# A change to a kernel

A Trainium2 kernel in raw Bass. Each change is traced through the code before it is run; then its result is given, and at the end why.

## The inputs

From the reference program:

~~~python
kernel_name = 'mk_adj_resnorm_d2_adj_r2_2effc1'
_drawn_inputs = setup_inputs
def setup_inputs(seed: int=0):
    np.random.seed(seed)
    _w = jnp.asarray
    def _rec_inputs():
        import jax
        import jax.numpy as jnp
        _gk = jax.random.key(seed)
        x = -0.000929 + 1 * jax.random.normal(jax.random.fold_in(_gk, 1), (8192, 64), jnp.float32)
        _w = (1.0 + jnp.arange(8192, dtype=jnp.float32)) ** (-0.5)
        _w = _w / _w.mean()
        _pij = jnp.clip(0.00195312 * _w[:, None] * _w[None, :], 0.0, 1.0)
        _a = jax.random.uniform(jax.random.fold_in(_gk, 2), (8192, 8192)) < _pij
        _a = jnp.logical_or(_a, jnp.eye(8192, dtype=bool))
        _af = _a.astype(jnp.float32)
        _af = _af * jax.random.uniform(jax.random.fold_in(_gk, 3), (8192, 8192), jnp.float32, 0.05, 1)
        adj = _af
        return (x, adj)
    x, adj = _rec_inputs()
    def _L0_gnn_setup():
        import jax, jax.numpy as jnp
        import numpy as np
        P_DROP = 0.1
        key = jax.random.key(seed)
        k1, k2, k3 = jax.random.split(key, 3)
        N, D = (8192, 64)
        x = jax.random.normal(k1, (N, D), dtype=jnp.float32)
        adj = jax.random.uniform(k2, (N, N), dtype=jnp.float32)
        u = jax.random.uniform(k3, (N, D), dtype=jnp.float32)
        return {'x': x, 'adj': adj, 'u': u}
    _L0_gnn_all = _L0_gnn_setup()
    _L0_gnn_in = {k: v for k, v in _L0_gnn_all.items() if k in ('u',)}
    del _L0_gnn_all
    def _L1_gnn_setup():
        import jax, jax.numpy as jnp
        import numpy as np
        N, D_IN, D_OUT = (8192, 64, 64)
        AVG_DEG = 32.0
        L2_EPS = 1e-12
        key = jax.random.key(seed)
        kx, ka, kw, kb = jax.random.split(key, 4)
        X = jax.random.normal(kx, (N, D_IN), dtype=jnp.float32)
        adj = (jax.random.uniform(ka, (N, N)) < AVG_DEG / N).astype(jnp.float32)
        bound = 1.0 / np.sqrt(2 * D_IN)
        W = jax.random.uniform(kw, (2 * D_IN, D_OUT), dtype=jnp.float32, minval=-bound, maxval=bound)
        b = jax.random.uniform(kb, (D_OUT,), dtype=jnp.float32, minval=-bound, maxval=bound)
        return {'X': X, 'adj': adj, 'W': W, 'b': b}
    _L1_gnn_all = _L1_gnn_setup()
    _L1_gnn_in = {k: v for k, v in _L1_gnn_all.items() if k in ('W', 'b')}
    del _L1_gnn_all
    return {'x': x, 'adj': adj, 'L0_gnn_u': _L0_gnn_in['u'], 'L1_gnn_W': _L1_gnn_in['W'], 'L1_gnn_b': _L1_gnn_in['b']}
def setup_inputs(seed=0):
    import zlib
    import numpy as np
    out = dict(_drawn_inputs(seed))
    spreads = {}
    factors = {'L1_gnn_b': 3.594}
    for name, (base, spread) in spreads.items():
        noise = np.random.default_rng([zlib.crc32(name.encode()), seed]).standard_normal(out[name].shape)
        drawn = base * np.exp(spread * noise) if base else spread * noise
        out[name] = jnp.asarray(drawn.astype(out[name].dtype))
    for name, factor in factors.items():
        out[name] = (out[name] * factor).astype(out[name].dtype)
    return out
~~~

## The kernel

This version passes the check below.

~~~python
from collections import namedtuple
from contextlib import ExitStack
import concourse.bass as bass
from concourse import mybir
N, D, P = 8192, 64, 128
BLK = 512
TPB = BLK // P
NB = N // BLK
P_DROP = 0.1
LN_EPS = 1e-5
L2_EPS = 1e-12
SLOTS = 18
KEPT = 12
DEFER = 13
AHEAD = 8
EARLY = 4
RUN = 2
CHUNKS = 4
STAGE = 4
SHORT = 1
XU_AFTER = (2, 4, 6)
UP_HALVES = {"U": (0, 1, 0, 1), "L": (0, 0, 0, 0), "CU": (1, 1, 1, 1), "C": ()}
Use = namedtuple("Use", "i j slot loads")
def keep_in_sbuf():
    def stay(i, j):
        return range(i, j + 1 if j < DEFER else NB)
    kept, live = set(), [0] * NB
    for i, j in sorted(((i, j) for i in range(NB) for j in range(i, NB)), key=lambda b: (len(stay(*b)), b)):
        if all(live[s] < KEPT for s in stay(i, j)):
            kept.add((i, j))
            for s in stay(i, j):
                live[s] += 1
    return kept
def spread(*lists):
    at = [((n - n % RUN + 0.5) / len(ls), m, x) for m, ls in enumerate(lists) for n, x in enumerate(ls)]
    return [x for _, _, x in sorted(at, key=lambda e: e[:2])]
def step_events(k):
    if k == 0:
        return [("U", j) for j in range(NB)]
    kept = keep_in_sbuf()
    wide = [("U", j) for j in range(k, NB) if (k, j) not in kept]
    band = [("U", j) for j in range(k, NB) if (k, j) in kept]
    low = [("L", j) for j in range(k - 1)]
    pairs = [("C", m, k - 1) for m in range((k + 1) // 2)][::-1] if k - 1 < DEFER else []
    if pairs and k % 2:
        pairs[0] = ("CU",) + pairs[0][1:] + ((band or wide).pop()[1],)
    free = spread(wide, low)
    head, rest = free[:AHEAD], free[AHEAD:]
    hot = [p for p in pairs if all(b in kept or b[0] == k for b in blocks_of(k, p))]
    cold = [p for p in pairs if p not in hot]
    return head + hot[:1] + spread(rest, cold, hot[1:]) + spread(band, [("L", k - 1)])
def closing_order():
    return [NB // 2 - 2, NB // 2 - 1] + list(range(NB // 2 - 3, -1, -1))
def blocks_of(k, ev):
    if ev[0] in "UL":
        return [(k, ev[1])]
    rows = [i for i in (2 * ev[1], 2 * ev[1] + 1) if i <= ev[2]]
    return [(i, ev[2]) for i in rows] + ([(k, ev[3])] if ev[0] == "CU" else [])
def closing_groups(m):
    return [[(i, j) for i in (2 * m, 2 * m + 1) if i <= j] for j in range(max(DEFER, 2 * m), NB)]
def plan():
    kept = keep_in_sbuf()
    groups = [blocks_of(k, ev) for k in range(NB) for ev in step_events(k)]
    groups += [g for m in closing_order() for g in closing_groups(m)]
    order = [b for g in groups for b in g]
    last = {b: n for n, b in enumerate(order)}
    free_at, sums_at, loads_in = [0] * SLOTS, [0] * SLOTS, [0] * SLOTS
    held, uses, loads, sums, met = {}, [], [], 0, set()
    for group in groups:
        begin = len(uses)
        for b in group:
            if b not in held:
                slot = min((s for s in range(SLOTS) if free_at[s] is not None and free_at[s] <= begin),
                           key=lambda s: (free_at[s], s))
                loads.append((b[0], b[1], slot, free_at[slot], sums_at[slot]))
                loads_in[slot] += 1
                free_at[slot] = None
                sums_at[slot] = 0
                held[b] = slot
            slot = held[b]
            if b not in met:
                met.add(b)
                sums += 1
                sums_at[slot] = sums
            uses.append(Use(b[0], b[1], slot, loads_in[slot]))
        for n, b in enumerate(group):
            if begin + n == last[b] or b not in kept:
                free_at[held.pop(b)] = begin + n + 1
    return uses, loads
def graph_layers_kernel(nc: bass.Bass, x: bass.AP, adj: bass.AP, u: bass.AP, w: bass.AP, b: bass.AP, out: bass.AP):
    fp32 = mybir.dt.float32
    ALU = mybir.AluOpType
    ACT = mybir.ActivationFunctionType
    AX = mybir.AxisListType
    PAIRS = NB // 2
    PT = 2 * TPB
    CT = N // P // CHUNKS
    uses, loads = plan()
    events = [step_events(k) for k in range(NB)]
    order = closing_order()
    step_end, group_end, n = [], [], 0
    for k in range(NB):
        for ev in events[k]:
            n += len(blocks_of(k, ev))
            if ev[0] in ("C", "CU"):
                group_end.append(n)
            if ev[0] != "C":
                end = n
        step_end.append(end)
    for m in order:
        n += sum(len(g) for g in closing_groups(m))
        group_end.append(n)
    with ExitStack() as ctx:
        def sb(name, shape):
            return ctx.enter_context(nc.sbuf_tensor(name, shape, fp32))
        def sem(name):
            return ctx.enter_context(nc.semaphore(name))
        adj_slots = sb("adj_slots", [P, SLOTS, TPB, BLK])
        feats = sb("feats", [P, N // P, 2 * D])
        agg2 = sb("agg2", [P, PAIRS, BLK])
        sums = sb("sums", [P, TPB, BLK])
        sums_folded = sb("sums_folded", [P, BLK])
        agg1 = sb("agg1", [P, BLK])
        stat = sb("stat", [P, 8, PT])
        rdeg = sb("rdeg", [P, N // P])
        ident = sb("ident", [P, P])
        ident_two = sb("ident_two", [P, D])
        ones = sb("ones", [P, 1])
        w_par = sb("w_par", [P, 2, 2 * D])
        bias = sb("bias", [P, D])
        psum = ctx.enter_context(nc.psum_tensor("psum", [P, 8, BLK], fp32))
        UP = [psum[:, 0, :], psum[:, 2, :]]
        LOW = [psum[D:2 * D, 1, :], psum[D:2 * D, 3, :]]
        COL = [psum[:, 4, :], psum[:, 5, :]]
        NAT = psum[:, 6, :]
        X1T = psum[:, 7, :]
        operands = [sums[:, 0:2, :], sums[:, 2:4, :]]
        work, squares = (sums_folded[:, n * TPB * D:(n + 1) * TPB * D].rearrange("p (t d) -> p t d", d=D)
                         for n in range(2))
        rows_work, rows_squares = (feats[:, n * PT:(n + 1) * PT, 0:D] for n in range(2))
        results = [agg2[:, m, :].rearrange("p (t d) -> p t d", d=D) for m in range(PAIRS)]
        x_stage = adj_slots[:, SLOTS - STAGE:SLOTS - STAGE // 2].rearrange("p s t n -> p (s t n)")
        u_stage = adj_slots[:, SLOTS - STAGE // 2:].rearrange("p s t n -> p (s t n)")
        slot_loaded = [sem(f"slot_loaded{s}") for s in range(SLOTS)]
        xu_loaded = [sem(f"xu_loaded{c}") for c in range(CHUNKS)]
        const_loaded = sem("const_loaded")
        masked = sem("masked")
        xd_ready = sem("xd_ready")
        consts_made = sem("consts_made")
        block_used = sem("block_used")
        summed = sem("summed")
        folded = sem("folded")
        up_out = sem("up_out")
        low_out = sem("low_out")
        nat_done = sem("nat_done")
        nat_read = sem("nat_read")
        ln_var = sem("ln_var")
        ln_std = sem("ln_std")
        x1_ready = sem("x1_ready")
        col_out = sem("col_out")
        x1t_done = sem("x1t_done")
        x1t_out = sem("x1t_out")
        z_done = sem("z_done")
        z_read = sem("z_read")
        agg_ready = sem("agg_ready")
        sq_ready = sem("sq_ready")
        norm_ready = sem("norm_ready")
        centred = sem("centred")
        squared = sem("squared")
        result_ready = sem("result_ready")
        stored = sem("stored")
        made = sem("made")
        dve_did = sem("dve_did")
        block = ctx.enter_context(nc.Block())
        @block.sync
        def _(sp):
            def load_xu(c):
                part = slice(c * CT * D, (c + 1) * CT * D)
                sp.dma_start(x_stage[:, part], x[:, part]).then_inc(xu_loaded[c], 16)
                sp.dma_start(u_stage[:, part], u[:, part]).then_inc(xu_loaded[c], 16)
            load_xu(0)
            staged = True
            for n, (i, j, slot, used, added) in enumerate(loads):
                if staged and slot >= SLOTS - STAGE:
                    sp.wait_ge(xd_ready, 2 * CHUNKS)
                    staged = False
                if used:
                    sp.wait_ge(block_used, used)
                if added:
                    sp.wait_ge(summed, added)
                sp.dma_start(adj_slots[:, slot], adj[i, j]).then_inc(slot_loaded[slot], 16)
                if n in XU_AFTER:
                    load_xu(1 + XU_AFTER.index(n))
                if n == 8:
                    for par in range(2):
                        own, agg = (1 - par) * D, par * D
                        sp.wait_ge(consts_made, 1)
                        sp.dma_start(w_par[agg:agg + D, par, 0:D], w[D:2 * D, :]).then_inc(const_loaded, 16)
                        sp.dma_start(w_par[own:own + D, par, 0:D], w[D:2 * D, :]).then_inc(const_loaded, 16)
                        sp.dma_start(w_par[own:own + D, par, D:2 * D], w[0:D, :]).then_inc(const_loaded, 16)
                    sp.dma_start(bias[:, :], b.partition_broadcast(P)).then_inc(const_loaded, 16)
        @block.gpsimd
        def _(pool):
            nc.gpsimd.memset(ident[:, :], 0.0).then_inc(made, 1)
            nc.gpsimd.memset(w_par[:, :, :], 0.0).then_inc(made, 1)
            nc.gpsimd.memset(ones[:, :], 1.0).then_inc(made, 1)
            nc.gpsimd.memset(agg2[0:D, 0, :], 0.0).then_inc(made, 1)
            pool.wait_ge(made, 4)
            nc.gpsimd.affine_select(out=ident[:, :], in_=ident[:, :], compare_op=ALU.not_equal, fill=1.0,
                                    base=0, pattern=[[-1, P]], channel_multiplier=1).then_inc(made, 1)
            pool.wait_ge(made, 5)
            nc.gpsimd.tensor_tensor(ident_two[:, :], ident[:, 0:D], ident[:, D:2 * D],
                                    ALU.add).then_inc(consts_made, 1)
        @block.scalar
        def _(act):
            for c in range(CHUNKS):
                tiles = slice(c * CT, (c + 1) * CT)
                part = slice(c * CT * D, (c + 1) * CT * D)
                act.wait_ge(masked, c + 1)
                nc.scalar.activation(feats[:, tiles, 0:D], u_stage[:, part].rearrange("p (t d) -> p t d", d=D),
                                     ACT.Copy, scale=1.0 / (1.0 - P_DROP)).then_inc(xd_ready, 1)
                nc.scalar.copy(feats[:, tiles, D:2 * D],
                               x_stage[:, part].rearrange("p (t d) -> p t d", d=D)).then_inc(xd_ready, 1)
            for k in range(NB):
                act.wait_ge(block_used, step_end[k])
                if k >= 1:
                    act.wait_ge(nat_done, k)
                nc.scalar.copy(agg1[:, :], UP[k % 2]).then_inc(up_out, 1)
                if k >= 1:
                    half = (k % 2) * D
                    nc.scalar.copy(agg2[half:half + D, k // 2, :], LOW[k % 2]).then_inc(low_out, 1)
                act.wait_ge(ln_var, k + 1)
                nc.scalar.activation(stat[:, 3, 0:TPB], stat[:, 2, 0:TPB], ACT.Sqrt).then_inc(ln_std, 1)
            def finish(q):
                act.wait_ge(sq_ready, 2 * q + 1)
                nc.scalar.activation(stat[:, 1, :], stat[:, 0, :], ACT.Sqrt).then_inc(norm_ready, 1)
                act.wait_ge(centred, q + 1)
                nc.scalar.activation(rows_squares, rows_work, ACT.Square).then_inc(squared, 1)
                act.wait_ge(sq_ready, 2 * q + 2)
                nc.scalar.activation(stat[:, 5, :], stat[:, 4, :], ACT.Sqrt).then_inc(norm_ready, 1)
                act.wait_ge(result_ready, q + 1)
                act.dma_start(out[:, order[q] * PT * D:(order[q] + 1) * PT * D],
                              agg2[:, order[q], :]).then_inc(stored, 16)
            for q, m in enumerate(order):
                act.wait_ge(x1t_done, q + 1)
                act.wait_ge(folded, NB)
                if q >= 2:
                    act.wait_ge(z_done, q - 1)
                nc.scalar.copy(operands[q % 2][D:2 * D, 0, :], X1T[D:2 * D, :]).then_inc(x1t_out, 1)
                nc.scalar.copy(operands[q % 2][0:D, 1, :], X1T[0:D, :]).then_inc(x1t_out, 1)
                if q >= 1:
                    finish(q - 1)
            finish(PAIRS - 1)
            act.wait_ge(stored, 16 * PAIRS)
        @block.vector
        def _(dve):
            did = [0]
            def then(ins):
                did[0] += 1
                ins.then_inc(dve_did, 1)
                dve.wait_ge(dve_did, did[0])
            def wide(a, t):
                return a.unsqueeze(2).to_broadcast([P, t, D])
            def mask(c):
                part = slice(c * CT * D, (c + 1) * CT * D)
                dve.wait_ge(xu_loaded[c], 32)
                nc.vector.scalar_tensor_tensor(out=u_stage[:, part], in0=u_stage[:, part], scalar=P_DROP,
                                               in1=x_stage[:, part], op0=ALU.is_ge,
                                               op1=ALU.mult).then_inc(masked, 1)
            use = iter(uses)
            added = [0]
            grouped = [0]
            opening = []
            def add_rows(v):
                dve.wait_ge(slot_loaded[v.slot], 16 * v.loads)
                if len(opening) < 2:
                    opening.append(v)
                if opening == [v]:
                    return
                blk = adj_slots[:, v.slot]
                if added[0]:
                    dve.wait_ge(summed, added[0])
                if opening[-1] == v:
                    if v.i >= 1:
                        dve.wait_ge(folded, v.i)
                    nc.vector.tensor_tensor(sums[:, :, :], adj_slots[:, opening[0].slot], blk,
                                            ALU.add).then_inc(summed, 2)
                    added[0] += 2
                else:
                    nc.vector.tensor_tensor(sums[:, :, :], sums[:, :, :], blk, ALU.add).then_inc(summed, 1)
                    added[0] += 1
            def fold_rows(k):
                opening.clear()
                dve.wait_ge(summed, added[0])
                then(nc.vector.tensor_tensor(sums[:, 0:2, :], sums[:, 0:2, :], sums[:, 2:4, :], ALU.add))
                if k >= 1:
                    dve.wait_ge(nat_done, k)
                    dve.wait_ge(x1_ready, k)
                nc.vector.tensor_tensor(sums_folded[:, :], sums[:, 0, :], sums[:, 1, :],
                                        ALU.add).then_inc(folded, 1)
            def centre_and_square(h, sq, total, t):
                then(nc.vector.tensor_reduce(total, h, AX.X, ALU.add))
                then(nc.vector.scalar_tensor_tensor(out=h, in0=wide(total, t), scalar=-1.0 / D, in1=h,
                                                    op0=ALU.mult, op1=ALU.add))
                then(nc.vector.tensor_tensor(sq, h, h, ALU.mult))
                then(nc.vector.tensor_reduce(total, sq, AX.X, ALU.add))
            def norm_rows(k):
                tiles = slice(k * TPB, (k + 1) * TPB)
                h = work
                agg = NAT[:, 0:TPB * D].rearrange("p (t d) -> p t d", d=D)
                dve.wait_ge(nat_done, k + 1)
                dve.wait_ge(xd_ready, 2 * CHUNKS)
                if k >= 1:
                    dve.wait_ge(x1_ready, k)
                then(nc.vector.tensor_tensor(h, agg, feats[:, tiles, D:2 * D], ALU.add))
                then(nc.vector.tensor_scalar(rdeg[:, tiles], NAT[:, TPB * D:TPB * D + TPB], 1.0, 1.0,
                                             ALU.add, ALU.max))
                nc.vector.reciprocal(rdeg[:, tiles], rdeg[:, tiles]).then_inc(nat_read, 1)
                centre_and_square(h, squares, stat[:, 0, 0:TPB], TPB)
                nc.vector.tensor_scalar(stat[:, 2, 0:TPB], stat[:, 0, 0:TPB], 1.0 / D, LN_EPS, ALU.mult,
                                        ALU.add).then_inc(ln_var, 1)
                dve.wait_ge(ln_std, k + 1)
                then(nc.vector.reciprocal(stat[:, 5, 0:TPB], stat[:, 3, 0:TPB]))
                nc.vector.tensor_tensor(feats[:, tiles, D:2 * D], h, wide(stat[:, 5, 0:TPB], TPB),
                                        ALU.mult).then_inc(x1_ready, 1)
            def add_column(m, j):
                g = grouped[0]
                top = 2 * D if 2 * m + 1 <= j else D
                row = min(j, 2 * m + 1)
                dve.wait_ge(block_used, group_end[g])
                if row >= 1:
                    dve.wait_ge(low_out, row)
                else:
                    dve.wait_ge(consts_made, 1)
                if g:
                    dve.wait_ge(col_out, g)
                nc.vector.tensor_tensor(agg2[0:top, m, :], COL[g % 2][0:top, :], agg2[0:top, m, :],
                                        ALU.add).then_inc(col_out, 1)
                grouped[0] += 1
            mask(0)
            for k in range(NB):
                for e, ev in enumerate(events[k]):
                    if e == EARLY and k >= 1:
                        norm_rows(k - 1)
                    if ev[0] in ("C", "CU"):
                        vs = [next(use) for _ in range(len(blocks_of(k, ev)))]
                        add_column(ev[1], ev[2])
                        if ev[0] == "CU":
                            add_rows(vs[-1])
                    else:
                        add_rows(next(use))
                    if k == 0 and e in XU_AFTER:
                        mask(1 + XU_AFTER.index(e))
                fold_rows(k)
            norm_rows(NB - 1)
            def normalise(q):
                m = order[q]
                tiles = slice(m * PT, (m + 1) * PT)
                z = psum[:, 2 * (q % 2):2 * (q % 2) + 2, :].rearrange("p r (c w) -> p (r c) w", w=2 * D)
                own = feats[:, tiles, D:2 * D]
                dve.wait_ge(z_done, q + 1)
                if q >= 1:
                    dve.wait_ge(result_ready, q)
                then(nc.vector.tensor_tensor(rows_work, z[:, :, 0:D], wide(rdeg[:, tiles], PT), ALU.mult))
                nc.vector.tensor_tensor(rows_work, z[:, :, D:2 * D], rows_work, ALU.add).then_inc(z_read, 1)
                dve.wait_ge(z_read, q + 1)
                then(nc.vector.tensor_tensor(rows_work, rows_work,
                                             bias[:, :].unsqueeze(1).to_broadcast([P, PT, D]), ALU.add))
                then(nc.vector.scalar_tensor_tensor(out=rows_squares, in0=rows_work, scalar=0.0,
                                                    in1=rows_work, op0=ALU.max, op1=ALU.mult))
                then(nc.vector.tensor_reduce(stat[:, 0, :], rows_squares, AX.X, ALU.add))
                nc.vector.tensor_scalar(stat[:, 0, :], stat[:, 0, :], L2_EPS * L2_EPS, None,
                                        ALU.max).then_inc(sq_ready, 1)
                dve.wait_ge(norm_ready, 2 * q + 1)
                then(nc.vector.reciprocal(stat[:, 2, :], stat[:, 1, :]))
                then(nc.vector.scalar_tensor_tensor(out=rows_work, in0=rows_work, scalar=0.0,
                                                    in1=wide(stat[:, 2, :], PT), op0=ALU.max, op1=ALU.mult))
                then(nc.vector.tensor_tensor(rows_work, rows_work, own, ALU.add))
                then(nc.vector.tensor_reduce(stat[:, 3, :], rows_work, AX.X, ALU.add))
                nc.vector.scalar_tensor_tensor(out=rows_work, in0=wide(stat[:, 3, :], PT), scalar=-1.0 / D,
                                               in1=rows_work, op0=ALU.mult, op1=ALU.add).then_inc(centred, 1)
            def finish(q):
                dve.wait_ge(squared, q + 1)
                then(nc.vector.tensor_reduce(stat[:, 3, :], rows_squares, AX.X, ALU.add))
                nc.vector.tensor_scalar(stat[:, 4, :], stat[:, 3, :], 1.0 / D, LN_EPS, ALU.mult,
                                        ALU.add).then_inc(sq_ready, 1)
                dve.wait_ge(norm_ready, 2 * q + 2)
                then(nc.vector.reciprocal(stat[:, 6, :], stat[:, 5, :]))
                nc.vector.tensor_tensor(results[order[q]], rows_work, wide(stat[:, 6, :], PT),
                                        ALU.mult).then_inc(result_ready, 1)
            grouped_in_steps = grouped[0]
            dve.wait_ge(x1_ready, NB)
            dve.wait_ge(block_used, step_end[-1])
            dve.wait_ge(const_loaded, 7 * 16)
            def close_columns(q):
                g, m = grouped[0], order[q]
                dve.wait_ge(block_used, group_end[g])
                dve.wait_ge(col_out, grouped_in_steps)
                dve.wait_ge(low_out, NB - 1)
                if q >= 2:
                    dve.wait_ge(z_done, q - 1)
                nc.vector.tensor_tensor(operands[q % 2][0:D, 0, :], COL[g % 2][0:D, :], agg2[0:D, m, :],
                                        ALU.add).then_inc(agg_ready, 1)
                nc.vector.tensor_tensor(operands[q % 2][D:2 * D, 1, :], COL[g % 2][D:2 * D, :],
                                        agg2[D:2 * D, m, :], ALU.add).then_inc(agg_ready, 1)
                grouped[0] += 1
            for q in range(PAIRS):
                if q == SHORT:
                    close_columns(q)
                    normalise(q - 1)
                elif q >= 1:
                    normalise(q - 1)
                    close_columns(q)
                else:
                    close_columns(q)
                if q >= 1:
                    finish(q - 1)
            normalise(PAIRS - 1)
            finish(PAIRS - 1)
        @block.tensor
        def _(pe):
            use = iter(uses)
            grouped = [0]
            known = [0]
            def x1_known(j):
                if j >= known[0]:
                    known[0] = j + 1
                    pe.wait_ge(x1_ready, j + 1)
            def arrived(v):
                pe.wait_ge(slot_loaded[v.slot], 16 * v.loads)
                return adj_slots[:, v.slot]
            def up(k, v, halves, seen, todo):
                blk = arrived(v)
                if v.i == 0 and v.j % (NB // CHUNKS) == 0:
                    pe.wait_ge(xd_ready, 2 * (v.j // (NB // CHUNKS)) + 2)
                for t, h in enumerate(halves):
                    todo[h] -= 1
                    yield nc.tensor.matmul(UP[k % 2][h * D:(h + 1) * D, :], feats[:, v.j * TPB + t, 0:D],
                                           blk[:, t, :], start=not seen[h], stop=not todo[h])
                    seen[h] = True
            def column(bank, v, seen, last):
                blk = arrived(v)
                h = v.i % 2
                for t in range(TPB):
                    yield nc.tensor.matmul(bank[h * D:(h + 1) * D, :], feats[:, v.j * TPB + t, D:2 * D],
                                           blk[:, t, :], start=not seen[h], stop=last and t == TPB - 1)
                    seen[h] = True
            def turn_back(k):
                pe.wait_ge(up_out, k + 1)
                if k >= 1:
                    pe.wait_ge(nat_read, k)
                else:
                    pe.wait_ge(consts_made, 1)
                for c in range(TPB):
                    for h in range(2):
                        nodes = slice(c * P + h * D, c * P + (h + 1) * D)
                        nc.tensor.matmul(NAT[h * D:(h + 1) * D, c * D:(c + 1) * D], agg1[:, nodes],
                                         ident_two[:, :], start=True, stop=True)
                pe.wait_ge(folded, k + 1)
                for c in range(TPB):
                    for h in range(2):
                        nodes = slice(c * P + h * D, c * P + (h + 1) * D)
                        done = nc.tensor.matmul(NAT[h * D:(h + 1) * D, TPB * D + c:TPB * D + c + 1],
                                                sums_folded[:, nodes], ones[:, :], start=True, stop=True)
                done.then_inc(nat_done, 1)
            for k in range(NB):
                if k >= 3:
                    pe.wait_ge(low_out, k - 2)
                seen = [False, False]
                todo = [0, 0]
                for ev in events[k]:
                    for h in UP_HALVES[ev[0]]:
                        todo[h] += 1
                assert min(todo) > 0
                lows, lows_todo = 0, TPB * k
                for e, ev in enumerate(events[k]):
                    if e == EARLY and k >= 1:
                        turn_back(k - 1)
                    if ev[0] == "U":
                        for done in up(k, next(use), UP_HALVES["U"], seen, todo):
                            pass
                        done.then_inc(block_used, 1)
                    elif ev[0] == "L":
                        v = next(use)
                        x1_known(v.j)
                        for t, _ in enumerate(up(k, v, UP_HALVES["L"], seen, todo)):
                            done = nc.tensor.matmul(LOW[k % 2], feats[:, v.j * TPB + t, D:2 * D],
                                                    adj_slots[:, v.slot, t, :],
                                                    start=not lows, stop=lows == lows_todo - 1)
                            lows += 1
                        done.then_inc(block_used, 1)
                    else:
                        g = grouped[0]
                        vs = [next(use) for _ in range(len(blocks_of(k, ev)))]
                        x1_known(ev[2])
                        if g >= 2:
                            pe.wait_ge(col_out, g - 1)
                        fresh = [False, False]
                        one = column(COL[g % 2], vs[0], fresh, True)
                        two = (up(k, vs[1], UP_HALVES["CU"], seen, todo) if ev[0] == "CU"
                               else column(COL[g % 2], vs[1], fresh, True))
                        for done_one, done in zip(one, two):
                            pass
                        done_one.then_inc(block_used, 1)
                        done.then_inc(block_used, 1)
                        grouped[0] += 1
            def turn_x1(q):
                m = order[q]
                x1_known(2 * m + 1)
                if q >= 1:
                    pe.wait_ge(x1t_out, 2 * q)
                for c in range(TPB):
                    for par in range(2):
                        half = (1 - par) * D
                        done = nc.tensor.matmul(X1T[half:half + D, c * P:(c + 1) * P],
                                                feats[:, (2 * m + par) * TPB + c, D:2 * D], ident[:, :],
                                                start=True, stop=True)
                done.then_inc(x1t_done, 1)
            def times_w(q):
                pe.wait_ge(agg_ready, 2 * q + 2)
                pe.wait_ge(x1t_out, 2 * q + 2)
                if q >= 2:
                    pe.wait_ge(z_read, q - 1)
                for par in range(2):
                    for c in range(TPB):
                        for h in range(2):
                            nodes = slice(c * P + h * D, c * P + (h + 1) * D)
                            done = nc.tensor.matmul(psum[h * D:(h + 1) * D, 2 * (q % 2) + par, c * P:(c + 1) * P],
                                                    operands[q % 2][:, par, nodes],
                                                    w_par[:, par, :], start=True, stop=True)
                done.then_inc(z_done, 1)
            pe.wait_ge(const_loaded, 7 * 16)
            in_steps = grouped[0]
            for q, m in enumerate(order):
                turn_x1(q)
                g = grouped[0]
                if q >= 2:
                    pe.wait_ge(agg_ready, 2 * (q - 1))
                else:
                    pe.wait_ge(col_out, in_steps - 1 + q)
                fresh = [False, False]
                ended = 0
                for pair in closing_groups(m):
                    j = pair[0][1]
                    vs = [next(use) for _ in pair]
                    x1_known(j)
                    runs = [column(COL[g % 2], v, fresh, j == NB - 1) for v in vs]
                    for dones in zip(*runs):
                        pass
                    for done in dones:
                        done.then_inc(block_used, 1)
                    if ended < 2 <= ended + len(pair):
                        if q == 0:
                            turn_back(NB - 1)
                        else:
                            times_w(q - 1)
                    ended += len(pair)
                grouped[0] += 1
            times_w(PAIRS - 1)
def kernel(x, adj, L0_gnn_u, L1_gnn_W, L1_gnn_b):
    import numpy as np
    import concourse.bacc as bacc
    from concourse.bass_utils import run_bass_kernel_spmd
    def by_tiles(a):
        return np.ascontiguousarray(np.asarray(a).reshape(N // P, P, D).transpose(1, 0, 2)).reshape(P, -1)
    nc = bacc.Bacc("TRN2", target_bir_lowering=False, num_devices=1)
    arrays = {
        "x": by_tiles(x),
        "adj": np.ascontiguousarray(
            np.asarray(adj).reshape(NB, BLK, NB, TPB, P).transpose(0, 2, 4, 3, 1)),
        "u": by_tiles(L0_gnn_u),
        "w": np.ascontiguousarray(L1_gnn_W),
        "b": np.ascontiguousarray(L1_gnn_b),
    }
    args = [nc.dram_tensor(f"in_{name}", a.shape, mybir.dt.float32, kind="ExternalInput").ap()
            for name, a in arrays.items()]
    out = nc.dram_tensor("out", (P, N // P * D), mybir.dt.float32, kind="ExternalOutput").ap()
    graph_layers_kernel(nc, *args, out)
    r = run_bass_kernel_spmd(nc, [{f"in_{name}": a for name, a in arrays.items()}], core_ids=[0])
    got = r.results[0]["out"]
    return np.ascontiguousarray(got.reshape(P, N // P, D).transpose(1, 0, 2)).reshape(N, D)
~~~

## The check

Each version is built for the chip and then run in the instruction-level simulator with its race detector on. The run must end, and the outputs must be finite and agree with the reference within bounds. A version can fail by a data race, a semaphore race, a deadlock, NaN or inf, wrong values, a read of memory that it has not written, or a refusal by the build. The simulator fills memory that was never written with NaN and refuses most reads of bytes that still belong to an earlier tile.

## Change 1, to the kernel above

~~~diff
--- before.py
+++ after.py
@@ -64,24 +64,19 @@
     groups += [g for m in closing_order() for g in closing_groups(m)]
     order = [b for g in groups for b in g]
     last = {b: n for n, b in enumerate(order)}
-    free_at, sums_at, loads_in = [0] * SLOTS, [0] * SLOTS, [0] * SLOTS
-    held, uses, loads, sums, met = {}, [], [], 0, set()
+    free_at, loads_in = [0] * SLOTS, [0] * SLOTS
+    held, uses, loads = {}, [], []
     for group in groups:
         begin = len(uses)
         for b in group:
             if b not in held:
                 slot = min((s for s in range(SLOTS) if free_at[s] is not None and free_at[s] <= begin),
                            key=lambda s: (free_at[s], s))
-                loads.append((b[0], b[1], slot, free_at[slot], sums_at[slot]))
+                loads.append((b[0], b[1], slot, free_at[slot]))
                 loads_in[slot] += 1
                 free_at[slot] = None
-                sums_at[slot] = 0
                 held[b] = slot
             slot = held[b]
-            if b not in met:
-                met.add(b)
-                sums += 1
-                sums_at[slot] = sums
             uses.append(Use(b[0], b[1], slot, loads_in[slot]))
         for n, b in enumerate(group):
             if begin + n == last[b] or b not in kept:
@@ -118,24 +113,24 @@
         adj_slots = sb("adj_slots", [P, SLOTS, TPB, BLK])
         feats = sb("feats", [P, N // P, 2 * D])
         agg2 = sb("agg2", [P, PAIRS, BLK])
-        sums = sb("sums", [P, TPB, BLK])
-        sums_folded = sb("sums_folded", [P, BLK])
+        closing_operands = sb("closing_operands", [P, TPB, BLK])
+        norm_scratch = sb("norm_scratch", [P, BLK])
         agg1 = sb("agg1", [P, BLK])
         stat = sb("stat", [P, 8, PT])
-        rdeg = sb("rdeg", [P, N // P])
+        lead = sb("lead", [P, N // P])
         ident = sb("ident", [P, P])
         ident_two = sb("ident_two", [P, D])
-        ones = sb("ones", [P, 1])
-        w_par = sb("w_par", [P, 2, 2 * D])
-        bias = sb("bias", [P, D])
+        w_par = sb("w_par", [P, 2, 2 * D + 1])
+        w_lead = sb("w_lead", [P, 2, D])
         psum = ctx.enter_context(nc.psum_tensor("psum", [P, 8, BLK], fp32))
         UP = [psum[:, 0, :], psum[:, 2, :]]
         LOW = [psum[D:2 * D, 1, :], psum[D:2 * D, 3, :]]
         COL = [psum[:, 4, :], psum[:, 5, :]]
-        NAT = psum[:, 6, :]
+        NAT = psum[:, 6, 0:TPB * D]
+        DEG = [psum[:, 6, TPB * D + n * PT:TPB * D + (n + 1) * PT] for n in range(2)]
         X1T = psum[:, 7, :]
-        operands = [sums[:, 0:2, :], sums[:, 2:4, :]]
-        work, squares = (sums_folded[:, n * TPB * D:(n + 1) * TPB * D].rearrange("p (t d) -> p t d", d=D)
+        operands = [closing_operands[:, 0:2, :], closing_operands[:, 2:4, :]]
+        work, squares = (norm_scratch[:, n * TPB * D:(n + 1) * TPB * D].rearrange("p (t d) -> p t d", d=D)
                          for n in range(2))
         rows_work, rows_squares = (feats[:, n * PT:(n + 1) * PT, 0:D] for n in range(2))
         results = [agg2[:, m, :].rearrange("p (t d) -> p t d", d=D) for m in range(PAIRS)]
@@ -143,13 +138,13 @@
         u_stage = adj_slots[:, SLOTS - STAGE // 2:].rearrange("p s t n -> p (s t n)")
         slot_loaded = [sem(f"slot_loaded{s}") for s in range(SLOTS)]
         xu_loaded = [sem(f"xu_loaded{c}") for c in range(CHUNKS)]
-        const_loaded = sem("const_loaded")
+        w_loaded = sem("w_loaded")
+        w_shifted = sem("w_shifted")
+        bias_loaded = sem("bias_loaded")
         masked = sem("masked")
         xd_ready = sem("xd_ready")
         consts_made = sem("consts_made")
         block_used = sem("block_used")
-        summed = sem("summed")
-        folded = sem("folded")
         up_out = sem("up_out")
         low_out = sem("low_out")
         nat_done = sem("nat_done")
@@ -180,14 +175,12 @@
                 sp.dma_start(u_stage[:, part], u[:, part]).then_inc(xu_loaded[c], 16)
             load_xu(0)
             staged = True
-            for n, (i, j, slot, used, added) in enumerate(loads):
+            for n, (i, j, slot, used) in enumerate(loads):
                 if staged and slot >= SLOTS - STAGE:
                     sp.wait_ge(xd_ready, 2 * CHUNKS)
                     staged = False
                 if used:
                     sp.wait_ge(block_used, used)
-                if added:
-                    sp.wait_ge(summed, added)
                 sp.dma_start(adj_slots[:, slot], adj[i, j]).then_inc(slot_loaded[slot], 16)
                 if n in XU_AFTER:
                     load_xu(1 + XU_AFTER.index(n))
@@ -195,20 +188,25 @@
                     for par in range(2):
                         own, agg = (1 - par) * D, par * D
                         sp.wait_ge(consts_made, 1)
-                        sp.dma_start(w_par[agg:agg + D, par, 0:D], w[D:2 * D, :]).then_inc(const_loaded, 16)
-                        sp.dma_start(w_par[own:own + D, par, 0:D], w[D:2 * D, :]).then_inc(const_loaded, 16)
-                        sp.dma_start(w_par[own:own + D, par, D:2 * D], w[0:D, :]).then_inc(const_loaded, 16)
-                    sp.dma_start(bias[:, :], b.partition_broadcast(P)).then_inc(const_loaded, 16)
+                        sp.dma_start(w_par[agg:agg + D, par, 0:D], w[D:2 * D, :]).then_inc(w_loaded, 16)
+                        sp.dma_start(w_par[own:own + D, par, 0:D], w[D:2 * D, :]).then_inc(w_loaded, 16)
+                        sp.dma_start(w_par[own:own + D, par, D:2 * D], w[0:D, :]).then_inc(w_loaded, 16)
+                    sp.dma_start(w_lead[:, 0, :], w[D, :].partition_broadcast(P)).then_inc(w_loaded, 16)
+                    sp.dma_start(w_lead[:, 1, :], w[0, :].partition_broadcast(P)).then_inc(w_loaded, 16)
+                if n == 8 + NB:
+                    sp.wait_ge(w_shifted, 5)
+                    for par in range(2):
+                        own = (1 - par) * D
+                        sp.dma_start(w_par[own:own + 1, par, D:2 * D], b.unsqueeze(0)).then_inc(bias_loaded, 16)
         @block.gpsimd
         def _(pool):
             nc.gpsimd.memset(ident[:, :], 0.0).then_inc(made, 1)
             nc.gpsimd.memset(w_par[:, :, :], 0.0).then_inc(made, 1)
-            nc.gpsimd.memset(ones[:, :], 1.0).then_inc(made, 1)
             nc.gpsimd.memset(agg2[0:D, 0, :], 0.0).then_inc(made, 1)
-            pool.wait_ge(made, 4)
+            pool.wait_ge(made, 3)
             nc.gpsimd.affine_select(out=ident[:, :], in_=ident[:, :], compare_op=ALU.not_equal, fill=1.0,
                                     base=0, pattern=[[-1, P]], channel_multiplier=1).then_inc(made, 1)
-            pool.wait_ge(made, 5)
+            pool.wait_ge(made, 4)
             nc.gpsimd.tensor_tensor(ident_two[:, :], ident[:, 0:D], ident[:, D:2 * D],
                                     ALU.add).then_inc(consts_made, 1)
         @block.scalar
@@ -243,7 +241,6 @@
                               agg2[:, order[q], :]).then_inc(stored, 16)
             for q, m in enumerate(order):
                 act.wait_ge(x1t_done, q + 1)
-                act.wait_ge(folded, NB)
                 if q >= 2:
                     act.wait_ge(z_done, q - 1)
                 nc.scalar.copy(operands[q % 2][D:2 * D, 0, :], X1T[D:2 * D, :]).then_inc(x1t_out, 1)
@@ -267,37 +264,18 @@
                 nc.vector.scalar_tensor_tensor(out=u_stage[:, part], in0=u_stage[:, part], scalar=P_DROP,
                                                in1=x_stage[:, part], op0=ALU.is_ge,
                                                op1=ALU.mult).then_inc(masked, 1)
-            use = iter(uses)
-            added = [0]
             grouped = [0]
-            opening = []
-            def add_rows(v):
-                dve.wait_ge(slot_loaded[v.slot], 16 * v.loads)
-                if len(opening) < 2:
-                    opening.append(v)
-                if opening == [v]:
-                    return
-                blk = adj_slots[:, v.slot]
-                if added[0]:
-                    dve.wait_ge(summed, added[0])
-                if opening[-1] == v:
-                    if v.i >= 1:
-                        dve.wait_ge(folded, v.i)
-                    nc.vector.tensor_tensor(sums[:, :, :], adj_slots[:, opening[0].slot], blk,
-                                            ALU.add).then_inc(summed, 2)
-                    added[0] += 2
-                else:
-                    nc.vector.tensor_tensor(sums[:, :, :], sums[:, :, :], blk, ALU.add).then_inc(summed, 1)
-                    added[0] += 1
-            def fold_rows(k):
-                opening.clear()
-                dve.wait_ge(summed, added[0])
-                then(nc.vector.tensor_tensor(sums[:, 0:2, :], sums[:, 0:2, :], sums[:, 2:4, :], ALU.add))
-                if k >= 1:
-                    dve.wait_ge(nat_done, k)
-                    dve.wait_ge(x1_ready, k)
-                nc.vector.tensor_tensor(sums_folded[:, :], sums[:, 0, :], sums[:, 1, :],
-                                        ALU.add).then_inc(folded, 1)
+            def shift_weights():
+                dve.wait_ge(consts_made, 1)
+                for half in range(2):
+                    nc.vector.memset(w_par[half * D:half * D + 1, :, 2 * D:], 1.0).then_inc(w_shifted, 1)
+                dve.wait_ge(w_loaded, 8 * 16)
+                lead2 = w_lead[:, 0, :].unsqueeze(1).to_broadcast([P, 2, D])
+                nc.vector.tensor_tensor(w_par[:, :, 0:D], w_par[:, :, 0:D], lead2, ALU.subtract).then_inc(w_shifted, 1)
+                for par in range(2):
+                    own = slice((1 - par) * D, (2 - par) * D)
+                    nc.vector.tensor_tensor(w_par[own, par, D:2 * D], w_par[own, par, D:2 * D], w_lead[own, 1, :],
+                                            ALU.subtract).then_inc(w_shifted, 1)
             def centre_and_square(h, sq, total, t):
                 then(nc.vector.tensor_reduce(total, h, AX.X, ALU.add))
                 then(nc.vector.scalar_tensor_tensor(out=h, in0=wide(total, t), scalar=-1.0 / D, in1=h,
@@ -307,21 +285,22 @@
             def norm_rows(k):
                 tiles = slice(k * TPB, (k + 1) * TPB)
                 h = work
-                agg = NAT[:, 0:TPB * D].rearrange("p (t d) -> p t d", d=D)
+                agg = NAT.rearrange("p (t d) -> p t d", d=D)
                 dve.wait_ge(nat_done, k + 1)
                 dve.wait_ge(xd_ready, 2 * CHUNKS)
                 if k >= 1:
                     dve.wait_ge(x1_ready, k)
-                then(nc.vector.tensor_tensor(h, agg, feats[:, tiles, D:2 * D], ALU.add))
-                then(nc.vector.tensor_scalar(rdeg[:, tiles], NAT[:, TPB * D:TPB * D + TPB], 1.0, 1.0,
-                                             ALU.add, ALU.max))
-                nc.vector.reciprocal(rdeg[:, tiles], rdeg[:, tiles]).then_inc(nat_read, 1)
+                nc.vector.tensor_tensor(h, agg, feats[:, tiles, D:2 * D], ALU.add).then_inc(nat_read, 1)
+                dve.wait_ge(nat_read, k + 1)
+                then(nc.vector.memset(feats[:, tiles, D:D + 1], 1.0))
                 centre_and_square(h, squares, stat[:, 0, 0:TPB], TPB)
                 nc.vector.tensor_scalar(stat[:, 2, 0:TPB], stat[:, 0, 0:TPB], 1.0 / D, LN_EPS, ALU.mult,
                                         ALU.add).then_inc(ln_var, 1)
                 dve.wait_ge(ln_std, k + 1)
                 then(nc.vector.reciprocal(stat[:, 5, 0:TPB], stat[:, 3, 0:TPB]))
-                nc.vector.tensor_tensor(feats[:, tiles, D:2 * D], h, wide(stat[:, 5, 0:TPB], TPB),
+                then(nc.vector.tensor_tensor(lead[:, tiles], h[:, :, 0], stat[:, 5, 0:TPB], ALU.mult))
+                nc.vector.tensor_tensor(feats[:, tiles, D + 1:2 * D], h[:, :, 1:D],
+                                        stat[:, 5, 0:TPB].unsqueeze(2).to_broadcast([P, TPB, D - 1]),
                                         ALU.mult).then_inc(x1_ready, 1)
             def add_column(m, j):
                 g = grouped[0]
@@ -343,29 +322,25 @@
                     if e == EARLY and k >= 1:
                         norm_rows(k - 1)
                     if ev[0] in ("C", "CU"):
-                        vs = [next(use) for _ in range(len(blocks_of(k, ev)))]
                         add_column(ev[1], ev[2])
-                        if ev[0] == "CU":
-                            add_rows(vs[-1])
-                    else:
-                        add_rows(next(use))
                     if k == 0 and e in XU_AFTER:
                         mask(1 + XU_AFTER.index(e))
-                fold_rows(k)
+                if k == 0:
+                    shift_weights()
             norm_rows(NB - 1)
             def normalise(q):
                 m = order[q]
                 tiles = slice(m * PT, (m + 1) * PT)
                 z = psum[:, 2 * (q % 2):2 * (q % 2) + 2, :].rearrange("p r (c w) -> p (r c) w", w=2 * D)
-                own = feats[:, tiles, D:2 * D]
+                own = feats[:, tiles, D + 1:2 * D]
                 dve.wait_ge(z_done, q + 1)
                 if q >= 1:
                     dve.wait_ge(result_ready, q)
-                then(nc.vector.tensor_tensor(rows_work, z[:, :, 0:D], wide(rdeg[:, tiles], PT), ALU.mult))
+                then(nc.vector.tensor_scalar(stat[:, 7, :], DEG[q % 2], 1.0, None, ALU.max))
+                then(nc.vector.reciprocal(stat[:, 7, :], stat[:, 7, :]))
+                then(nc.vector.tensor_tensor(rows_work, z[:, :, 0:D], wide(stat[:, 7, :], PT), ALU.mult))
                 nc.vector.tensor_tensor(rows_work, z[:, :, D:2 * D], rows_work, ALU.add).then_inc(z_read, 1)
                 dve.wait_ge(z_read, q + 1)
-                then(nc.vector.tensor_tensor(rows_work, rows_work,
-                                             bias[:, :].unsqueeze(1).to_broadcast([P, PT, D]), ALU.add))
                 then(nc.vector.scalar_tensor_tensor(out=rows_squares, in0=rows_work, scalar=0.0,
                                                     in1=rows_work, op0=ALU.max, op1=ALU.mult))
                 then(nc.vector.tensor_reduce(stat[:, 0, :], rows_squares, AX.X, ALU.add))
@@ -375,7 +350,8 @@
                 then(nc.vector.reciprocal(stat[:, 2, :], stat[:, 1, :]))
                 then(nc.vector.scalar_tensor_tensor(out=rows_work, in0=rows_work, scalar=0.0,
                                                     in1=wide(stat[:, 2, :], PT), op0=ALU.max, op1=ALU.mult))
-                then(nc.vector.tensor_tensor(rows_work, rows_work, own, ALU.add))
+                then(nc.vector.tensor_tensor(rows_work[:, :, 0], rows_work[:, :, 0], lead[:, tiles], ALU.add))
+                then(nc.vector.tensor_tensor(rows_work[:, :, 1:D], rows_work[:, :, 1:D], own, ALU.add))
                 then(nc.vector.tensor_reduce(stat[:, 3, :], rows_work, AX.X, ALU.add))
                 nc.vector.scalar_tensor_tensor(out=rows_work, in0=wide(stat[:, 3, :], PT), scalar=-1.0 / D,
                                                in1=rows_work, op0=ALU.mult, op1=ALU.add).then_inc(centred, 1)
@@ -391,7 +367,6 @@
             grouped_in_steps = grouped[0]
             dve.wait_ge(x1_ready, NB)
             dve.wait_ge(block_used, step_end[-1])
-            dve.wait_ge(const_loaded, 7 * 16)
             def close_columns(q):
                 g, m = grouped[0], order[q]
                 dve.wait_ge(block_used, group_end[g])
@@ -454,14 +429,8 @@
                 for c in range(TPB):
                     for h in range(2):
                         nodes = slice(c * P + h * D, c * P + (h + 1) * D)
-                        nc.tensor.matmul(NAT[h * D:(h + 1) * D, c * D:(c + 1) * D], agg1[:, nodes],
-                                         ident_two[:, :], start=True, stop=True)
-                pe.wait_ge(folded, k + 1)
-                for c in range(TPB):
-                    for h in range(2):
-                        nodes = slice(c * P + h * D, c * P + (h + 1) * D)
-                        done = nc.tensor.matmul(NAT[h * D:(h + 1) * D, TPB * D + c:TPB * D + c + 1],
-                                                sums_folded[:, nodes], ones[:, :], start=True, stop=True)
+                        done = nc.tensor.matmul(NAT[h * D:(h + 1) * D, c * D:(c + 1) * D], agg1[:, nodes],
+                                                ident_two[:, :], start=True, stop=True)
                 done.then_inc(nat_done, 1)
             for k in range(NB):
                 if k >= 3:
@@ -525,11 +494,15 @@
                     for c in range(TPB):
                         for h in range(2):
                             nodes = slice(c * P + h * D, c * P + (h + 1) * D)
-                            done = nc.tensor.matmul(psum[h * D:(h + 1) * D, 2 * (q % 2) + par, c * P:(c + 1) * P],
+                            nc.tensor.matmul(psum[h * D:(h + 1) * D, 2 * (q % 2) + par, c * P:(c + 1) * P],
                                                     operands[q % 2][:, par, nodes],
-                                                    w_par[:, par, :], start=True, stop=True)
+                                                    w_par[:, par, 0:2 * D], start=True, stop=True)
+                            done = nc.tensor.matmul(DEG[q % 2][h * D:(h + 1) * D, par * TPB + c:par * TPB + c + 1],
+                                                    operands[q % 2][:, par, nodes],
+                                                    w_par[:, par, 2 * D:], start=True, stop=True)
                 done.then_inc(z_done, 1)
-            pe.wait_ge(const_loaded, 7 * 16)
+            pe.wait_ge(w_shifted, 5)
+            pe.wait_ge(bias_loaded, 2 * 16)
             in_steps = grouped[0]
             for q, m in enumerate(order):
                 turn_x1(q)
~~~

### Trace

1. The diff, in order.
   - `plan` drops `sums_at`, `met` and the fifth load field.
   - `sums` becomes `closing_operands`, `sums_folded` becomes `norm_scratch`, and `rdeg` becomes `lead`. `ones` and `bias` go. `w_par` gains column 128, and `w_lead` [P,2,64] is new.
   - `NAT` becomes bank 6 columns 0..255. `DEG[0]` and `DEG[1]` are bank 6 columns 256..263 and 264..271.
   - Semaphores `w_loaded`, `w_shifted` and `bias_loaded` replace `const_loaded`. `summed` and `folded` go.
   - SP loads two broadcast weight rows at n=8 and the bias rows at n=24.
   - Pool makes three memsets. ACT loses the `folded` wait.
   - DVE loses the row sums, gains `shift_weights`, and puts 1.0 in feature 0 of x1.
   - `normalise` reads `DEG`. `turn_back` loses the degree matmuls, and `times_w` gains them.

2. Slot reuse. DVE no longer reads `adj_slots` as adjacency. The remaining readers are matmuls, counted by `block_used`, and SP still has `sp.wait_ge(block_used, used)`. The staging slots 14..17 are also read by DVE masks and ACT copies. `masked` feeds ACT, and `xd_ready` 8 gates the first load there. Closed. The removed `next(use)` calls on DVE had their own iterator. PE keeps its own, and the DVE groups count through `grouped`.

3. Pool counts: three memsets give `made` 3, `affine_select` gives 4, and `pool.wait_ge(made, 4)` matches. The `w_par` and `agg2` memsets precede `consts_made`, so DVE's memset of column 128 after `dve.wait_ge(consts_made, 1)` is ordered.

4. Weight counts. At n=8 SP issues three DMAs for each of two parities plus two `w_lead` DMAs, making 8, or 128 increments. DVE waits `8 * 16`. Only the full total is used, which is what the Trainium skill's DMA page requires. `w_shifted` gets 2 memsets, 1 wide subtract and 2 own subtracts, which is 5. The three regions (column 128, columns 0..63, columns 64..127) do not overlap. `bias_loaded` gets two DMAs, or 32, as PE waits.

5. Can SP at n=24 deadlock on `w_shifted` 5? `shift_weights` comes after DVE's k=0 events, which are only masks. Their x/u chunks are issued at n=0, 2, 4 and 6, and the weights at n=8. Loads 16..24 need PE uses of row 0, which need `xd_ready`, produced by ACT from masks alone. DVE needs nothing from load 24 or later before shifting. No cycle. There are at least 136 distinct blocks, so n=24 is reached.

6. Algebra. A layer-normalised row sums to zero, so sum x_d W_d equals sum over d>=1 of x_d (W_d - W_0). Row 0 of each aggregate half becomes W[64]-W[64]=0, so the degree carried in feature 0 adds nothing to z. The own half's columns 0..63 also have a zero row 0. In columns 64..127 the own row 0 is zero and then receives the bias, multiplied by the 1.0 from `turn_x1`. For par=0, own=64, and the bias goes to partition 64. For par=1 it goes to partition 0. Both match `operands`. The agg half's columns 64..127 remain zero from the Pool memset.

7. Degree. Column 128 is 1.0 on partitions 0 and 64. One of these meets the aggregated ones (the adjacency sum), the other the node's own 1.0, so `DEG` holds degree + 1. `max(...,1)` and the reciprocal reproduce `rdeg`. Index `par * TPB + c` matches z's `(r c)` order. LOW, COL and agg2 cover every j for each i, so the degree is complete.

8. `norm_rows`. h reads features 64..127 before `memset(feats[:, tiles, D:D + 1], 1.0)`, with `nat_read` k+1 waited between. The last op writes D+1.. and raises `x1_ready`. The memset and `lead` are already complete through `then`. PE reads x1 only after `x1_known`. NAT has one DVE reader now, which raises `nat_read`, so `turn_back` is still held. `norm_scratch` has no PE reader any more. Reuse follows `x1_ready`.

9. `closing_operands` had been adjacency sums, hence ACT's `folded` wait. Nothing else writes it before closing, so the removal loses no order. Every half is written by DVE or ACT before `times_w`, by `agg_ready` and `x1t_out`. `stat[:, 7, :]` is written before it is read, and its next writer follows through `then`.

10. Legality and space. Widths 63 on both sides agree. `lead[:, tiles]` is [P,8] against `rows_work[:, :, 0]`, also [P,8]. `DEG` matmuls output [64,1] fp32 at partitions 0 or 64. Each DVE op has at most one PSUM tensor input. SBUF bytes per partition: 147456+32768+16384+8192+2048+2048 = 208896, plus stat 256, lead 256, ident 512, ident_two 256, w_par 1032 and w_lead 512, total 211720. The usable space is about 208 KiB. It fits, with growth of 260 bytes.

11. PSUM accumulation. Each `DEG` matmul uses start=True and clears bank 6's bits on its quadrants. NAT and DEG hold only single-matmul results, so no open group is damaged. The clear does not touch data.

12. Does `times_w` write bank 6 while DVE reads it? `DEG[0]` and `DEG[1]` share a bank. For q>=2, DVE runs `normalise(q-1)` before `close_columns(q)`, and `normalise` waits on its own reads through `then`. PE's wait `agg_ready` 2q+2 therefore covers the DEG read. For `times_w(0)`, `agg_ready` 2 follows `norm_rows(NB - 1)`, so NAT's last read is done.

13. The exception is q=1. `if q == SHORT` runs `close_columns(1)` first, raising `agg_ready` to 4, and then `normalise(0)` reads `DEG[0]`. `times_w(1)` waits `agg_ready` 4 and `x1t_out` 4. `z_read` is waited only for q>=2. No printed wait orders PE's write of `DEG[1]` after DVE's read of `DEG[0]`. The bytes differ (columns 264..271 against 256..263) but the bank and partitions are the same. The Trainium skill's PSUM page says to guard by bank and quadrant, since simultaneous access by two engines collides.

14. Do they coincide? `times_w(1)` is issued at PE's q=2, after `turn_x1(2)` (8 matmuls of 128 columns) and the first pair (10,13),(11,13), which is 8 matmuls of 512 columns. DVE begins once q=1's blocks are used: two 512-element adds, about 0.65 us each, then the 8-element DEG read, its `z_done` 1 long met. The read ends near 1.5 us. PE at the same point still has microseconds of fp32 matmuls, unless DVE is delayed. DVE had little else queued. On the expected schedule the accesses are apart; by waits alone they are unordered.

15. Weighing. Counts, algebra, space and reuse close. The riskiest access is the `DEG[1]` write beside the `DEG[0]` read in bank 6. No byte is shared, and the separation rests on PE's intervening work, not a wait. If bank pairs are judged purely by waits, a race is reported at q=1; if judged by bytes or by actual overlap, the run ends correctly. The forecast leans to a pass, with B as the main alternative.

Verdict before the run: it passes the check (chance of passing: 66 in 100).

### Result

The version failed with a data race.

~~~text
PsumBankConflict: PSUM bank conflict (core 0): PE WRITE(psum) and the earlier DVE READ(psum) both use PSUM bank 6, partitions 0-31, and nothing orders them: the earlier instruction is DVE instruction #223 and engine PE is only synchronized with DVE instructions through #222.
Prior Instruction I-1506 : DVE TensorScalarPtr wait:S[z_done]>=1 out=[dt.float32@stat_set+56:[[64, 128], [1, 8]]] in=[dt.float32@psum_set+3328:[[4096, 128], [1, 8]], 1] op0=AluOpType.max reverse0=False op1=AluOpType.bypass reverse1=False apply_transpose=False is_tensor_scalar_addr=False is_scalar_tensor_tensor=False is_tensor_tensor_scan=False negate_second_output=False  update:S[dve_did]++1
Current Instruction I-4400 :  PE Matmult out=[dt.float32@psum_set+3336:[[4096, 64], [1, 1]]] in=[dt.float32@w_par_set+128:[[258, 128], [1, 1]], dt.float32@closing_operands_set+1024:[[2048, 128], [1, 64]]] start_tensor_calc=True stop_tensor_calc=True tile_size=(128, 64) tile_position=(0, 0) 
~~~

## Trying a fix

Step 13 found it. DVE #223, with `z_done` 1, reads `DEG[0]` (psum element 3328); PE I-4400 writes `DEG[1]` (3336) in `times_w(1)`, also bank 6. `agg_ready` 4 precedes that read. PE must wait for `normalise(0)`, whose `z_read` 1 follows it.

~~~diff
--- before.py
+++ after.py
@@ -489,6 +489,6 @@
                 pe.wait_ge(agg_ready, 2 * q + 2)
                 pe.wait_ge(x1t_out, 2 * q + 2)
-                if q >= 2:
-                    pe.wait_ge(z_read, q - 1)
+                if q >= 1:
+                    pe.wait_ge(z_read, q)
                 for par in range(2):
                     for c in range(TPB):
~~~

`z_read` q is raised by `normalise(q - 1)` after its `DEG` read has completed, so every later `times_w(q)` is ordered behind it. No cycle appears: that increment needs `z_done` q from the preceding `times_w`, and for q=1 nothing later. The next increment needs `z_done` q+1, so the count is safe. Space is unchanged. What remains is a fault hidden by the first stop, such as in values or the bias rows; the recount finds none. Chance of passing: 91 in 100.

The patched version passed the check.

The run confirms that waiting for `z_read` 1 before `times_w(1)` cures the conflict; the patched version was not run on a chip. The added order reaches only q=1, since `agg_ready` already held `times_w(q)` behind `z_read` q from q=2. It gives up the overlap of `times_w(1)` with `normalise(0)`'s reads of banks 0 and 1. A separate count raised by the `DEG` read would be narrower.

## Why change 1 failed

The message states the rule and the Trainium skill's PSUM page agrees: order engines by bank and quadrant, not by address.

In the original kernel the same `SHORT` order was safe. `times_w(1)` wrote banks 2 and 3 while `normalise(0)` read banks 0 and 1, and bank 6 was guarded by `nat_read`.

On a chip, the PSUM page says overlapping accesses raise `PSUM_COLLISION` and can corrupt the read. Whether these two would overlap is not run.

The trace in hindsight. Step 13 found the exact pair. Step 14 then weighed it by estimated durations, and step 15 left open whether bank pairs are judged by waits or by overlap. The check names a race detector and fails a version by a data race, and step 13 itself cites the rule to guard PSUM by bank and quadrant. Those, with the missing wait, already pointed to a data race.

The timing in step 14 was also thin. "PE at the same point still has microseconds" assumed that PE begins its q=2 work no earlier than DVE begins its adds, and that the fp32 rate is slow. Neither is printed as an ordering. Step 14 was also wrong that `z_done` 1 is "long met". `closing_groups(7)` has one block at j=14 and two at j=15, so `times_w(0)` runs only after the last blocks of q=1. PE raises `z_done` 1 after those blocks and just before it starts q=2, so the estimate that the read ends near 1.5 us has no basis.

Step 12's orders for q=0 and q>=2 hold, and the patched version still rests on them for q=0. Step 5 was wrong that loads 16 and 17 need PE uses of row 0: they are the first loads into slots 16 and 17, so their `used` is 0 and `xd_ready` 8 holds them. Its finding that no cycle exists stands. Recounting gives the same 211720 bytes, 128 weight increments and five `w_shifted` increments. The run showed no second fault behind the first.

To carry over. When a change puts both halves of a double-buffered PSUM region into the same bank and quadrants, find for each PE write a wait that covers the other half's last DVE read, especially at an iteration whose order is swapped. Spare time between the two accesses is not an order.
